# A change to a kernel

A Trainium2 kernel in Tile. Each change is traced through the code before it is run; then its result is given, and at the end why.

## The inputs

The reference program's inputs, by name, type and shape:

~~~text
x: float32 [16, 1024, 256]
adj: int32 [1024, 1024]
L0_gnn_W: float32 [256, 256]
L0_gnn_a: float32 [128]
L1_gnn_W: float32 [256, 256]
L1_gnn_a: float32 [512, 1]
L2_gnn_W: float32 [256, 256]
L2_gnn_a: float32 [4, 128]
L3_gnn_W: float32 [256, 256]
L3_gnn_a: float32 [512, 1]
~~~

## The kernel

This version passes the check below.

~~~python
from contextlib import ExitStack
import concourse.bass as bass
import concourse.tile as tile
from concourse import mybir
from concourse._compat import with_exitstack
from concourse.masks import make_identity
F32 = mybir.dt.float32
BF16 = mybir.dt.bfloat16
I32 = mybir.dt.int32
U8 = mybir.dt.uint8
AF = mybir.ActivationFunctionType
ALU = mybir.AluOpType
AX = mybir.AxisListType
PSUM = bass.MemoryType.PSUM
P = 128
EPS = 1e-5
SHIFT = 60.0
STREAMS = 4
WBUFS = 18
AFTER_FOUR = (-3, -2, -1, 0, 1, 1, 2, 2, 3, 3, 4, 4, 5, 5, 6, 6, 7, 8, 8, 10)
SOON = (0, 0, 1, 2, 3, 3, 4, 4, 5, 5, 5, 5, 6, 6, 7, 7, 8, 9, 9, 11)
AFTER_ONE = (0, 1, 2, 3, 4, 4, 5, 5, 6, 6, 7, 7, 8, 8, 9, 9, 10, 11, 11, 13)
LATE = (0, 0, 1, 1, 2, 2, 3, 3, 3, 3, 3, 3, 4, 4, 4, 4, 5, 6, 6, 8)
LAYERS = [
    (4, 0.2, 0, 0),
    (1, 0.2, 0, 0),
    (4, 0.2, 128, 1),
    (1, 0.01, 0, 1),
]
@with_exitstack
def kernel_body(ctx: ExitStack, tc: tile.TileContext, x, adj, ws, avs, out):
    nc = tc.nc
    B, N, F = x.shape
    C = N // P
    K = F // P
    HALF = C // 2
    const = ctx.enter_context(tc.tile_pool(name="const", bufs=1))
    ident = const.tile([P, P], F32, name="ident")
    make_identity(nc, ident)
    neghalf = const.tile([P, C], F32, name="neghalf")
    nc.gpsimd.memset(neghalf, -0.5)
    half1 = const.tile([P, 1], F32, name="half1")
    nc.gpsimd.memset(half1, 0.5)
    ones = const.tile([P, P], F32, name="ones")
    nc.gpsimd.memset(ones, 1.0)
    identb = const.tile([P, P], BF16, name="identb")
    masks = [const.tile([P, C, N], U8, name=f"mask{i}") for i in range(2)]
    wx = []
    for l, (H, _, _, _) in enumerate(LAYERS):
        wx.append(const.tile([P, K, F + 2 * H], F32, name=f"wx{l}"))
    nbias = [const.tile([P, 1], F32, name=f"nbias{l}") for l in range(len(LAYERS))]
    rbias = [const.tile([P, 1], F32, name=f"rbias{l}") for l in range(len(LAYERS))]
    cbias = [const.tile([P, 1], F32, name=f"cbias{l}") for l in range(len(LAYERS))]
    shift60 = const.tile([P, 1], F32, name="shift60")
    nc.gpsimd.memset(shift60, SHIFT)
    xpool = ctx.enter_context(tc.tile_pool(name="xpool", bufs=STREAMS))
    prep = ctx.enter_context(tc.tile_pool(name="prep", bufs=2))
    small = ctx.enter_context(tc.tile_pool(name="small", bufs=4))
    work = ctx.enter_context(tc.tile_pool(name="work", bufs=2))
    ps_g = ctx.enter_context(tc.tile_pool(name="ps_g", bufs=2, space=PSUM))
    ps_acc = ctx.enter_context(tc.tile_pool(name="ps_acc", bufs=2, space=PSUM))
    dram = ctx.enter_context(tc.tile_pool(name="dram", bufs=4, space=bass.MemoryType.DRAM))
    ps_p = ctx.enter_context(tc.tile_pool(name="ps_p", bufs=2, space=PSUM))
    L = len(LAYERS)
    steps = order_of_steps(B, L)
    xs = {}
    state = [dict() for _ in steps]
    def load_weights(l):
        nc.sync.dma_start(out=wx[l][:, :, 0:F], in_=ws[l].rearrange("(k p) f -> p k f", p=P))
    def weight_columns(l):
        H, slope, hs, _ = LAYERS[l]
        D = F // H
        st = {}
        def vectors():
            st["a"] = prep.tile([P, HALF, H, D], F32, name="e")
            for part in range(2):
                nc.sync.dma_start(
                    out=st["a"][:, part],
                    in_=bass.AP(tensor=avs[l].tensor, offset=avs[l].offset + part * D,
                                ap=[[0, P], [hs, H], [1, D]]),
                )
        def columns():
            for k in range(K):
                for part in range(2):
                    prod = st["a"][:, 2 + part]
                    nc.vector.tensor_mul(
                        prod, wx[l][:, k, 0:F].rearrange("p (h d) -> p h d", h=H),
                        st["a"][:, part])
                    nc.vector.tensor_reduce(
                        wx[l][:, k, F + part * H:F + (part + 1) * H], prod, AX.X, ALU.add)
            st["sq"] = small.tile([P, K, H], F32, name="sq", bufs=1)
            wd = wx[l][:, :, F + H:F + 2 * H]
            nc.vector.tensor_tensor(st["sq"], wd, wd, op=ALU.mult)
        def bound():
            pn = ps_p.tile([P, H], F32, name="pp")
            for k in range(K):
                nc.tensor.matmul(pn, lhsT=ones, rhs=st["sq"][:, k, :], start=(k == 0),
                                 stop=(k == K - 1))
            top = small.tile([P, 1], F32, name="top", bufs=1)
            nc.vector.tensor_reduce(top, pn, AX.X, ALU.max)
            nc.gpsimd.tensor_tensor(top, top, half1, op=ALU.pow)
            nc.gpsimd.tensor_scalar(cbias[l], top, 16.01, None, op0=ALU.mult)
            nc.gpsimd.tensor_scalar(nbias[l], top, -16.01 * slope, None, op0=ALU.mult)
            nc.gpsimd.tensor_scalar(rbias[l], top, -16.01 * (1.0 - slope), SHIFT,
                                    op0=ALU.mult, op1=ALU.add)
        return vectors, columns, bound
    def mask_block(jc):
        st = {}
        def fetch_block():
            st["raw"] = work.tile([P, C, P], I32, name="w", bufs=WBUFS)
            nc.scalar.dma_start(out=st["raw"], in_=adj.rearrange("(c p) j -> p c j", p=P)[
                :, :, jc * P:(jc + 1) * P])
        def sign():
            st["sgn"] = work.tile([P, 2, C, P], BF16, name="w", bufs=WBUFS)
            nc.vector.tensor_scalar(st["sgn"][:, 0], st["raw"], -1.0, 1.0, op0=ALU.max,
                                    op1=ALU.min)
        def turn():
            pm = st["pm"] = ps_acc.tile([P, C, P], BF16, name="acc")
            for c in range(C):
                nc.tensor.transpose(pm[:, c, :], st["sgn"][:, 0, c, :], identb)
        def mask():
            pm = st["pm"].rearrange("p c i -> p (c i)")
            nc.vector.tensor_scalar(masks[0][:, jc, :], pm, 0.0, None, op0=ALU.is_gt)
            nc.scalar.activation(masks[1][:, jc, :], pm, AF.Square)
        return fetch_block, sign, turn, mask
    def load(b):
        xs[b] = xpool.tile([P, C, F], F32, name="x")
        nc.sync.dma_start(out=xs[b], in_=x[b].rearrange("(c p) f -> p c f", p=P))
    def preparation(n):
        b, l = steps[n]
        H, slope, _, _ = LAYERS[l]
        D = F // H
        st = state[n]
        def stats(half):
            if half == 0:
                st["bn"] = small.tile([P, C, 6], F32, name="bn")
            bn = st["bn"]
            for c in range(half * HALF, (half + 1) * HALF):
                nc.vector.bn_stats(bn[:, c, :], xs[b][:, c, :])
            if half == 1:
                m0, s0, m1, s1 = (bn[:, :, i] for i in (1, 2, 4, 5))
                rstd = st["rstd"] = small.tile([P, C], F32, name="rstd")
                shift = st["shift"] = small.tile([P, C], F32, name="shift")
                dev = small.tile([P, C], F32, name="dev")
                nc.gpsimd.tensor_tensor(dev, m0, m1, op=ALU.subtract)
                nc.gpsimd.tensor_tensor(dev, dev, dev, op=ALU.mult)
                nc.gpsimd.tensor_scalar(dev, dev, 0.25, EPS, op0=ALU.mult, op1=ALU.add)
                nc.gpsimd.tensor_tensor(rstd, s0, s1, op=ALU.add)
                nc.gpsimd.tensor_scalar(rstd, rstd, 1.0 / F, None, op0=ALU.mult)
                nc.gpsimd.tensor_tensor(rstd, rstd, dev, op=ALU.add)
                nc.gpsimd.tensor_tensor(rstd, rstd, neghalf, op=ALU.pow)
                nc.gpsimd.tensor_tensor(shift, m0, m1, op=ALU.add)
                nc.gpsimd.tensor_tensor(shift, shift, rstd, op=ALU.mult)
                nc.gpsimd.tensor_scalar(shift, shift, -0.5, None, op0=ALU.mult)
        def normalise(half):
            xn = st["xn", half] = prep.tile([P, HALF, F], F32, name="xn")
            for q in range(HALF):
                c = half * HALF + q
                nc.scalar.activation(xn[:, q, :], xs[b][:, c, :], AF.Identity,
                                     bias=st["shift"][:, c:c + 1], scale=st["rstd"][:, c:c + 1])
        def transpose(half, k):
            if k == 0:
                st["hT", half] = prep.tile([P, K, HALF * P], F32, name="hT")
            pt = ps_p.tile([P, HALF, P], F32, name="pp")
            for q in range(HALF):
                nc.tensor.transpose(pt[:, q, :], st["xn", half][:, q, k * P:(k + 1) * P], ident)
            nc.scalar.activation(st["hT", half][:, k, :], pt.rearrange("p q i -> p (q i)"),
                                 AF.Relu)
        def project(c):
            if c == 0:
                st["whx"] = prep.tile([P, C, H, D + 1], F32, name="whx", bufs=3)
                st["sd"] = small.tile([P, C, 2 * H], F32, name="sd")
            whx = st["whx"]
            half, q = divmod(c, HALF)
            pw = ps_p.tile([P, F + 2 * H], F32, name="pp")
            for k in range(K):
                nc.tensor.matmul(pw, lhsT=st["hT", half][:, k, q * P:(q + 1) * P],
                                 rhs=wx[l][:, k, :], start=(k == 0), stop=(k == K - 1))
            nc.scalar.activation(whx[:, c, :, D], pw[:, F + H:F + 2 * H], AF.Exp, bias=nbias[l],
                                 scale=slope)
            nc.scalar.activation(st["sd"][:, c, :], pw[:, F:F + 2 * H], AF.Copy)
            if H == 1:
                nc.scalar.activation(whx[:, c, 0, 0:D], pw[:, 0:D], AF.Copy,
                                     scale=whx[:, c, 0, D:D + 1])
            else:
                nc.scalar.activation(whx[:, c, :, 0:D],
                                     pw[:, 0:F].rearrange("p (h d) -> p h d", h=H), AF.Copy)
                nc.gpsimd.tensor_tensor(whx[:, c, :, 0:D], whx[:, c, :, 0:D],
                                        whx[:, c, :, D:D + 1].to_broadcast([P, H, D]),
                                        op=ALU.mult)
        def factors():
            sd = st["sd"]
            rcol = st["rcol"] = small.tile([P, C, H], F32, name="rcol")
            nc.scalar.activation(rcol, sd[:, :, H:2 * H], AF.Exp, bias=rbias[l],
                                 scale=1.0 - slope)
            gcol = st["gcol"] = small.tile([P, C, H], F32, name="gcol")
            nc.scalar.activation(gcol, sd[:, :, 0:H], AF.Relu, bias=cbias[l])
            nc.scalar.activation(gcol, gcol, AF.Exp, bias=shift60, scale=-(1.0 - slope))
        def rows():
            pt = ps_p.tile([C * H, P], F32, name="pp")
            nc.tensor.transpose(pt, st["gcol"].rearrange("p c h -> p (c h)"), ident)
            gT = small.tile([C * H, P], F32, name="gT", bufs=2)
            nc.scalar.activation(gT, pt, AF.Copy)
            st["grow"] = dram.tile([H, C, P], F32, name="grow")
            nc.sync.dma_start(out=st["grow"].rearrange("h c i -> c h i"), in_=gT)
        out = [lambda: stats(0), lambda: stats(1), lambda: normalise(0), lambda: normalise(1)]
        for half in range(2):
            out += [lambda half=half, k=k: transpose(half, k) for k in range(K)]
            out += [lambda c=c: project(c) for c in range(half * HALF, (half + 1) * HALF)]
        out += [factors, rows, lambda: fetch_heads(n + 1), lambda: None]
        return [(at, piece) for at, piece in zip(agenda_of[n], out, strict=True)]
    def fetch(n, h):
        gs = state[n]["gs", h] = work.tile([P, N], F32, name="gs", bufs=2)
        nc.sync.dma_start(out=gs, in_=state[n]["grow"][h].rearrange("c i -> (c i)")
                          .partition_broadcast(P))
    def broadcast(n, h):
        g = state[n]["g", h] = ps_g.tile([P, N], F32, name="g")
        nc.scalar.activation(g, state[n]["gs", h], AF.Copy)
    def weights(n, h, jc):
        w = state[n]["w", h, jc] = work.tile([P, N], F32, name="w", bufs=WBUFS)
        nc.vector.scalar_tensor_tensor(w, state[n]["g", h], state[n]["rcol"][:, jc, h:h + 1],
                                       masks[LAYERS[steps[n][1]][3]][:, jc, :],
                                       op0=ALU.max, op1=ALU.mult)
    def aggregate(n, h, i0, per):
        H = LAYERS[steps[n][1]][0]
        D = F // H
        st = state[n]
        if h == 0 and i0 == 0:
            st["y"] = work.tile([P, C, H, D + 1], F32, name="y")
        acc = ps_acc.tile([P, per, D + 1], F32, name="acc")
        cols = P // 2 if H > 1 else P
        for q in range(per):
            for jc in range(C):
                for o in range((i0 + q) * P, (i0 + q + 1) * P, cols):
                    nc.tensor.matmul(acc[o % P:o % P + cols, q, :],
                                     lhsT=st["w", h, jc][:, o:o + cols],
                                     rhs=st["whx"][:, jc, h, :], start=(jc == 0),
                                     stop=(jc == C - 1))
        nc.scalar.activation(st["y"][:, i0:i0 + per, h, :], acc, AF.Copy)
    def finish(n):
        b, l = steps[n]
        H = LAYERS[l][0]
        D = F // H
        st = state[n]
        def views(half):
            s = slice(half * HALF, (half + 1) * HALF)
            return (xs[b][:, s, :].rearrange("p c (h d) -> p (c h) d", h=H),
                    st["y"][:, s, :, 0:D].rearrange("p c h d -> p (c h) d"),
                    st["r"][:, s, :].rearrange("p c h -> p (c h)"))
        def divide():
            st["r"] = small.tile([P, C, H], F32, name="r")
            nc.vector.reciprocal(st["r"], st["y"][:, :, :, D])
        def scaled(half):
            xh, yh, r = views(half)
            nc.gpsimd.tensor_tensor(yh, yh, r[:, :, None].to_broadcast([P, HALF * H, D]),
                                    op=ALU.mult)
            if l < L - 1:
                e = st["e", half] = prep.tile([P, HALF * H, D], F32, name="e")
                nc.gpsimd.tensor_scalar(e, yh, 0.0, -3.0e38, op0=ALU.min, op1=ALU.max)
        def exponential(half):
            if l < L - 1:
                nc.scalar.activation(st["e", half], st["e", half], AF.Exp)
        def add(half):
            xh, yh, r = views(half)
            if l < L - 1:
                e = st["e", half]
                nc.vector.scalar_tensor_tensor(e, e, -1.0, yh, op0=ALU.add, op1=ALU.max)
                nc.gpsimd.tensor_add(xh, xh, e)
                return
            nc.vector.scalar_tensor_tensor(xh, yh, 0.0, xh, op0=ALU.max, op1=ALU.add)
        def store(half):
            nc.sync.dma_start(
                out=out[b, half * HALF * P:(half + 1) * HALF * P, :].rearrange(
                    "(c p) f -> p c f", p=P), in_=xs[b][:, half * HALF:(half + 1) * HALF, :])
            if half == 1 and b + STREAMS < B:
                load(b + STREAMS)
        return [(0, divide), (0, lambda: scaled(0)), (1, lambda: scaled(1)),
                (1, lambda: exponential(0)), (2, lambda: exponential(1)),
                (2, lambda: add(0)), (3, lambda: add(1))] + (
                    [(4, lambda: store(0)), (4, lambda: store(1))] if l == L - 1 else [])
    def groups(n):
        if LAYERS[steps[n][1]][0] == 1:
            return [(0, i, 1) for i in range(C)]
        return [(h, i, HALF) for h in range(LAYERS[steps[n][1]][0]) for i in (0, HALF)]
    tiles = [(n, h, jc) for n, (b, l) in enumerate(steps) for h in range(LAYERS[l][0])
             for jc in range(C)]
    place = {t: i for i, t in enumerate(tiles)}
    done = {"tiles": 0, "g": 0, "gs": 0, "rows": 0, "free": 0, "prepared": 0}
    agenda = []
    def prepare(upto):
        while agenda and agenda[0][0] <= upto:
            _, n, piece, last = agenda.pop(0)
            piece()
            if last:
                done["prepared"] = n + 1
    def plan(n):
        new = preparation(n)
        agenda.extend((at, n, piece, i == len(new) - 1) for i, (at, piece) in enumerate(new))
        agenda.sort(key=lambda a: a[:2])
    def fetch_heads(below=0):
        done["rows"] = max(done["rows"], below)
        while done["gs"] < min(done["g"] + 2 * C, len(tiles)):
            n, h, _ = tiles[done["gs"]]
            if n >= done["rows"]:
                break
            fetch(n, h)
            done["gs"] += C
    def emit_tiles(upto, must=False):
        while done["tiles"] < min(upto, len(tiles)):
            i = done["tiles"]
            while done["g"] <= min(i + C // 2, len(tiles) - 1):
                n, h, _ = tiles[done["g"]]
                if n >= done["prepared"]:
                    if i < done["g"] or not must:
                        break
                    prepare(max(a[0] for a in agenda if a[1] == n))
                broadcast(n, h)
                done["g"] += C
                fetch_heads()
            if i >= done["g"]:
                return
            weights(*tiles[i])
            done["tiles"] += 1
    last, agenda_of = {}, []
    for n, (b, l) in enumerate(steps):
        free = 8 * (last[b % STREAMS] + 1) + (8 if l == 0 else 5) if b % STREAMS in last else -99
        last[b % STREAMS] = n
        start = 8 * (n - 2)
        before = [LAYERS[steps[max(n - i, 0)][1]][0] for i in (0, 1, 2)]
        if before[2] == 1:
            kind = SOON if before[:2] == [4, 1] else AFTER_ONE
        else:
            kind = SOON if l == 0 else AFTER_FOUR
        if free > start + kind[0]:
            kind = LATE
            start = max(free, agenda_of[-1][0] + 5)
        agenda_of.append([start + k for k in kind] if n > 1 else [-2] * 10 + [-1] * 10)
        if n > 2:
            was = agenda_of[n - 1]
            assert agenda_of[n][2] >= was[4] and agenda_of[n][3] >= was[10]
    ending = []
    later = {}
    with tc.manual_schedule():
        blocks = [mask_block(jc) for jc in range(C)]
        layer = [weight_columns(l) for l in range(L)]
        load(0)
        load_weights(0)
        layer[0][0]()
        for jc in range(C):
            blocks[jc][0]()
        load(1)
        nc.vector.tensor_copy(identb, ident)
        first = [piece for _, piece in preparation(0)]
        first[0]()
        first[1]()
        layer[0][1]()
        layer[0][2]()
        first[2]()
        first[3]()
        for jc in range(3):
            for piece in blocks[jc][1:]:
                piece()
        for i, jc in ((4, 3), (6, 4), (10, 5), (12, None), (14, None)):
            if jc is not None:
                blocks[jc][1]()
            first[i]()
            first[i + 1]()
            if i == 6:
                first[8]()
                first[9]()
            if jc is not None:
                blocks[jc][2]()
                blocks[jc][3]()
        for piece in first[16:]:
            piece()
        for jc in range(6, C):
            for piece in blocks[jc][1:]:
                piece()
        done["prepared"] = 1
        plan(1)
        planned = 2
        prepare(-2)
        emit_tiles(C, must=True)
        prepare(-1)
        for i in range(1, STREAMS):
            load_weights(i)
            if i > 1:
                load(i)
        for l, at in ((1, 1), (2, 8 * 3 + 5), (3, 8 * 5 + 5)):
            for i, piece in enumerate(layer[l]):
                later[at + i] = piece
        for n in range(len(steps)):
            for k, (h, i0, per) in enumerate(groups(n)):
                while planned < len(steps) and agenda_of[planned][0] <= 8 * n + k:
                    plan(planned)
                    planned += 1
                emit_tiles(place[n, h, C - 1] + 1, must=True)
                aggregate(n, h, i0, per)
                if i0 + per == C:
                    done["free"] = place[n, h, C - 1] + 1
                while ending and ending[0][0] <= k:
                    ending.pop(0)[1]()
                if 8 * n + k in later:
                    later[8 * n + k]()
                prepare(8 * n + k)
                ahead = 6 if per > 1 else 3
                emit_tiles(min(done["tiles"] + ahead, done["free"] + WBUFS))
            for _, piece in ending:
                piece()
            ending = finish(n)
        for _, piece in ending:
            piece()
def order_of_steps(B, L):
    depth = B // STREAMS * L
    one = [[(k // L * STREAMS + s, k % L) for k in range(depth)] for s in range(STREAMS)]
    turns = [0, 1, 2, 0, 3, 2] + [0, 1, 2, 3] * (depth - 4) + [1, 0, 3, 2, 1, 0, 3, 2, 1, 3]
    return [one[s].pop(0) for s in turns]
_OUT = ((16, 1024, 256), "float32")
def kernel(**inputs):
    import numpy as np
    import concourse.bacc as bacc
    from concourse.bass_utils import run_bass_kernel_spmd
    nc = bacc.Bacc("TRN2", target_bir_lowering=False, num_devices=1)
    arrays, aps = {}, {}
    for name, a in inputs.items():
        a = np.ascontiguousarray(a)
        arrays[f"in_{name}"] = a
        aps[name] = nc.dram_tensor(f"in_{name}", a.shape, mybir.dt.from_np(a.dtype),
                                   kind="ExternalInput").ap()
    out = nc.dram_tensor("out_0", _OUT[0], mybir.dt.from_np(np.dtype(_OUT[1])),
                         kind="ExternalOutput").ap()
    with tile.TileContext(nc) as tc:
        kernel_body(tc, aps["x"], aps["adj"], [aps[f"L{l}_gnn_W"] for l in range(4)],
                         [aps[f"L{l}_gnn_a"] for l in range(4)], out)
    r = run_bass_kernel_spmd(nc, [arrays], core_ids=[0])
    return r.results[0]["out_0"]
~~~

## The check

Each version is built for the chip and then run in the instruction-level simulator with its race detector on. The run must end, and the outputs must be finite and agree with the reference within bounds. A version can fail by a data race, a semaphore race, a deadlock, NaN or inf, wrong values, a read of memory that it has not written, or a refusal by the build. The simulator fills memory that was never written with NaN and refuses most reads of bytes that still belong to an earlier tile. Tile gives a tile its slot at its first write; tiles of one tag take their slots in the order in which the code first writes them, while other ready work may be reordered; a deadlock over slots is found when the kernel is built.

## Change 1, to the kernel above

~~~diff
--- before.py
+++ after.py
@@ -53,6 +53,7 @@
     cbias = [const.tile([P, 1], F32, name=f"cbias{l}") for l in range(len(LAYERS))]
     shift60 = const.tile([P, 1], F32, name="shift60")
     nc.gpsimd.memset(shift60, SHIFT)
+    warm = const.tile([P, 1], F32, name="warm")
     xpool = ctx.enter_context(tc.tile_pool(name="xpool", bufs=STREAMS))
     prep = ctx.enter_context(tc.tile_pool(name="prep", bufs=2))
     small = ctx.enter_context(tc.tile_pool(name="small", bufs=4))
@@ -65,16 +66,16 @@
     steps = order_of_steps(B, L)
     xs = {}
     state = [dict() for _ in steps]
-    def load_weights(l):
-        nc.sync.dma_start(out=wx[l][:, :, 0:F], in_=ws[l].rearrange("(k p) f -> p k f", p=P))
+    def load_weights(l, queue=nc.sync):
+        queue.dma_start(out=wx[l][:, :, 0:F], in_=ws[l].rearrange("(k p) f -> p k f", p=P))
     def weight_columns(l):
         H, slope, hs, _ = LAYERS[l]
         D = F // H
         st = {}
-        def vectors():
+        def vectors(queue=nc.sync):
             st["a"] = prep.tile([P, HALF, H, D], F32, name="e")
             for part in range(2):
-                nc.sync.dma_start(
+                queue.dma_start(
                     out=st["a"][:, part],
                     in_=bass.AP(tensor=avs[l].tensor, offset=avs[l].offset + part * D,
                                 ap=[[0, P], [hs, H], [1, D]]),
@@ -104,28 +105,38 @@
             nc.gpsimd.tensor_scalar(rbias[l], top, -16.01 * (1.0 - slope), SHIFT,
                                     op0=ALU.mult, op1=ALU.add)
         return vectors, columns, bound
-    def mask_block(jc):
+    pairs = {}
+    def mask_rows(c):
         st = {}
-        def fetch_block():
-            st["raw"] = work.tile([P, C, P], I32, name="w", bufs=WBUFS)
-            nc.scalar.dma_start(out=st["raw"], in_=adj.rearrange("(c p) j -> p c j", p=P)[
-                :, :, jc * P:(jc + 1) * P])
+        def fetch_rows():
+            st["raw"] = work.tile([P, N], I32, name="w", bufs=WBUFS)
+            nc.sync.dma_start(out=st["raw"], in_=adj[c * P:(c + 1) * P, :])
         def sign():
-            st["sgn"] = work.tile([P, 2, C, P], BF16, name="w", bufs=WBUFS)
+            st["sgn"] = work.tile([P, 2, N], BF16, name="w", bufs=WBUFS)
             nc.vector.tensor_scalar(st["sgn"][:, 0], st["raw"], -1.0, 1.0, op0=ALU.max,
                                     op1=ALU.min)
         def turn():
-            pm = st["pm"] = ps_acc.tile([P, C, P], BF16, name="acc")
-            for c in range(C):
-                nc.tensor.transpose(pm[:, c, :], st["sgn"][:, 0, c, :], identb)
-        def mask():
-            pm = st["pm"].rearrange("p c i -> p (c i)")
-            nc.vector.tensor_scalar(masks[0][:, jc, :], pm, 0.0, None, op0=ALU.is_gt)
-            nc.scalar.activation(masks[1][:, jc, :], pm, AF.Square)
-        return fetch_block, sign, turn, mask
-    def load(b):
+            if c < HALF:
+                if c % 2 == 0:
+                    pairs[c // 2] = ps_g.tile([P, 2, C, P], BF16, name="g")
+                pm = pairs[c // 2][:, c % 2]
+            else:
+                pm = ps_acc.tile([P, C, P], BF16, name="acc")
+            st["pm"] = pm
+            for jc in range(C):
+                nc.tensor.transpose(pm[:, jc, :], st["sgn"][:, 0, jc * P:(jc + 1) * P], identb)
+        def positive():
+            nc.vector.tensor_scalar(masks[0][:, :, c * P:(c + 1) * P], st["pm"], 0.0, None,
+                                    op0=ALU.is_gt)
+        def nonzero():
+            nc.scalar.activation(masks[1][:, :, c * P:(c + 1) * P], st["pm"], AF.Square)
+        return fetch_rows, sign, turn, positive, nonzero
+    def load(b, parts=1):
         xs[b] = xpool.tile([P, C, F], F32, name="x")
-        nc.sync.dma_start(out=xs[b], in_=x[b].rearrange("(c p) f -> p c f", p=P))
+        xb = x[b].rearrange("(c p) f -> p c f", p=P)
+        for i in range(parts):
+            q = slice(i * C // parts, (i + 1) * C // parts)
+            nc.sync.dma_start(out=xs[b][:, q], in_=xb[:, q])
     def preparation(n):
         b, l = steps[n]
         H, slope, _, _ = LAYERS[l]
@@ -137,21 +148,28 @@
             bn = st["bn"]
             for c in range(half * HALF, (half + 1) * HALF):
                 nc.vector.bn_stats(bn[:, c, :], xs[b][:, c, :])
-            if half == 1:
-                m0, s0, m1, s1 = (bn[:, :, i] for i in (1, 2, 4, 5))
-                rstd = st["rstd"] = small.tile([P, C], F32, name="rstd")
-                shift = st["shift"] = small.tile([P, C], F32, name="shift")
-                dev = small.tile([P, C], F32, name="dev")
-                nc.gpsimd.tensor_tensor(dev, m0, m1, op=ALU.subtract)
-                nc.gpsimd.tensor_tensor(dev, dev, dev, op=ALU.mult)
-                nc.gpsimd.tensor_scalar(dev, dev, 0.25, EPS, op0=ALU.mult, op1=ALU.add)
-                nc.gpsimd.tensor_tensor(rstd, s0, s1, op=ALU.add)
-                nc.gpsimd.tensor_scalar(rstd, rstd, 1.0 / F, None, op0=ALU.mult)
-                nc.gpsimd.tensor_tensor(rstd, rstd, dev, op=ALU.add)
-                nc.gpsimd.tensor_tensor(rstd, rstd, neghalf, op=ALU.pow)
-                nc.gpsimd.tensor_tensor(shift, m0, m1, op=ALU.add)
-                nc.gpsimd.tensor_tensor(shift, shift, rstd, op=ALU.mult)
-                nc.gpsimd.tensor_scalar(shift, shift, -0.5, None, op0=ALU.mult)
+            if n == 0:
+                combine(slice(half * HALF, (half + 1) * HALF), nc.vector)
+            elif half == 1:
+                combine(slice(0, C), nc.gpsimd)
+        def combine(q, engine):
+            bn = st["bn"]
+            m0, s0, m1, s1 = (bn[:, q, i] for i in (1, 2, 4, 5))
+            if q.start == 0:
+                st["rstd"] = small.tile([P, C], F32, name="rstd")
+                st["shift"] = small.tile([P, C], F32, name="shift")
+                st["dev"] = small.tile([P, C], F32, name="dev")
+            rstd, shift, dev = (st[i][:, q] for i in ("rstd", "shift", "dev"))
+            engine.tensor_tensor(dev, m0, m1, op=ALU.subtract)
+            engine.tensor_tensor(dev, dev, dev, op=ALU.mult)
+            engine.tensor_scalar(dev, dev, 0.25, EPS, op0=ALU.mult, op1=ALU.add)
+            engine.tensor_tensor(rstd, s0, s1, op=ALU.add)
+            engine.tensor_scalar(rstd, rstd, 1.0 / F, None, op0=ALU.mult)
+            engine.tensor_tensor(rstd, rstd, dev, op=ALU.add)
+            nc.gpsimd.tensor_tensor(rstd, rstd, neghalf[:, q], op=ALU.pow)
+            engine.tensor_tensor(shift, m0, m1, op=ALU.add)
+            engine.tensor_tensor(shift, shift, rstd, op=ALU.mult)
+            engine.tensor_scalar(shift, shift, -0.5, None, op0=ALU.mult)
         def normalise(half):
             xn = st["xn", half] = prep.tile([P, HALF, F], F32, name="xn")
             for q in range(HALF):
@@ -341,53 +359,69 @@
     ending = []
     later = {}
     with tc.manual_schedule():
-        blocks = [mask_block(jc) for jc in range(C)]
+        blocks = [mask_rows(c) for c in range(C)]
         layer = [weight_columns(l) for l in range(L)]
-        load(0)
-        load_weights(0)
-        layer[0][0]()
-        for jc in range(C):
-            blocks[jc][0]()
+        load(0, 2)
+        layer[0][0](nc.scalar)
+        load_weights(0, nc.scalar)
+        for c in range(C):
+            blocks[c][0]()
         load(1)
+        load_weights(1)
+        nc.scalar.activation(warm, half1, AF.Exp)
         nc.vector.tensor_copy(identb, ident)
         first = [piece for _, piece in preparation(0)]
+        turned, signed, masked = iter(range(C)), iter(range(C)), iter((0, 4, 5, 6, 1, 2, 3, 7))
+        def sign_and_mask(second=True):
+            c = next(signed, None)
+            if c is not None:
+                blocks[c][1]()
+                blocks[c][2]()
+            if second:
+                c = next(turned, None)
+                if c is not None:
+                    blocks[c][3]()
+        def other_mask(count):
+            for _ in range(count):
+                c = next(masked, None)
+                if c is not None:
+                    blocks[c][4]()
         first[0]()
         first[1]()
+        first[2]()
         layer[0][1]()
+        first[3]()
+        sign_and_mask(False)
         layer[0][2]()
-        first[2]()
-        first[3]()
-        for jc in range(3):
-            for piece in blocks[jc][1:]:
-                piece()
-        for i, jc in ((4, 3), (6, 4), (10, 5), (12, None), (14, None)):
-            if jc is not None:
-                blocks[jc][1]()
-            first[i]()
-            first[i + 1]()
-            if i == 6:
-                first[8]()
-                first[9]()
-            if jc is not None:
-                blocks[jc][2]()
-                blocks[jc][3]()
+        sign_and_mask()
+        for at in (4, 10):
+            first[at]()
+            first[at + 1]()
+            sign_and_mask()
+            first[at + 2]()
+            first[at + 3]()
+            sign_and_mask()
+            other_mask(1)
+            first[at + 4]()
+            first[at + 5]()
+            sign_and_mask()
+            other_mask(1)
         for piece in first[16:]:
             piece()
-        for jc in range(6, C):
-            for piece in blocks[jc][1:]:
-                piece()
+        sign_and_mask()
+        other_mask(C)
         done["prepared"] = 1
         plan(1)
         planned = 2
-        prepare(-2)
+        for _ in range(2):
+            agenda.pop(0)[2]()
         emit_tiles(C, must=True)
         prepare(-1)
-        for i in range(1, STREAMS):
+        for i in range(2, STREAMS):
             load_weights(i)
-            if i > 1:
-                load(i)
-        for l, at in ((1, 1), (2, 8 * 3 + 5), (3, 8 * 5 + 5)):
-            for i, piece in enumerate(layer[l]):
+            load(i)
+        for l, at in ((1, 1), (2, 8 * 3 + 3), (3, 8 * 5 + 3)):
+            for i, piece in zip((0, 1, 7), layer[l]):
                 later[at + i] = piece
         for n in range(len(steps)):
             for k, (h, i0, per) in enumerate(groups(n)):
~~~

### Trace

1. The hunks in order:
- `warm`: a new const tile [P,1] F32.
- `load_weights` and `vectors` take a queue argument.
- `mask_block(jc)` becomes `mask_rows(c)`. It loads row blocks of adj, uses tag "w" for `raw`/`sgn`, and puts the transposes for c<4 in ps_g tag "g" (pairs) and for c>=4 in ps_acc tag "acc". The mask is split into `positive` and `nonzero`.
- `load` gains `parts`.
- `stats` calls `combine`, per half on the vector engine for n==0, and whole on gpsimd otherwise.
- The prologue is reordered, with iterators `signed`, `turned`, `masked`.
- `prepare(-2)` becomes two pops, and `load_weights(1)` moves earlier.
- `later` uses offsets (0, 1, 7) with bases 1, 27, 43.

2. Is the SBUF total still legal with `warm`? In bytes per partition:
- const: 512+32+4+512+256+16384+8352+48+4 = 26104
- xpool: 32768
- prep: 8192+8192+8192+24960 = 49536
- work: 73728+8192+16640 = 98560
- small: 768+3·128+1024+512+512+512+1024+32+4 = 4772

The old sum is 211740 and the Trainium skill's usable figure is about 208 KiB, so about 1,200 bytes remain. Rounding each [P,1] tile up to 32 bytes costs under 500. `warm` adds 4 to 32. It fits.

3. Is the mask the same matrix? Before, `pm[j, c, i]` was adj[cP+i, jcP+j], stored in `masks[..][:, jc, :]`. Now raw[p, j] = adj[cP+p, j]. The transpose of columns `jc * P:(jc + 1) * P` gives pm[j, jc, p], stored at `masks[0][:, :, c * P:(c + 1) * P]`. For c=3, jc=5 this is masks[j, 5, 384+p] = adj[384+p, 640+j], the same element. Both sides are [128, 8, 128]. All eight c cover all 1024 columns.

4. PSUM fit. `[P, 2, C, P]` BF16 is 2·8·128·2 = 4096 bytes, equal to `g` [P, 1024] F32. Each `c % 2` half is exactly 2048 bytes, one bank, so no transpose output crosses a bank. The acc tile is 2048 bytes. The banks are still 4+2+2 = 8. The transposes write their input dtype, as the skill's PSUM page allows. They do not accumulate, so cleared bits harm nothing.

5. Are the iterators exhausted exactly, and is any `st["pm"]` read before its turn? By hand:
- call 1 (False): sign0, turn0
- call 2: sign1, turn1, pos0
- at=4: sign2, turn2, pos1; then sign3, turn3, pos2, nonzero0; then sign4, turn4, pos3, nonzero4
- at=10: sign5, turn5, pos4; then sign6, turn6, pos5, nonzero5; then sign7, turn7, pos6, nonzero6
- tail: pos7, then nonzero 1, 2, 3, 7

Every positive and nonzero follows its own turn. Sixteen mask writes fill both masks.

6. Can acc slots deadlock? Slots go 4, 5, then 6 reuses 4's slot and 7 reuses 5's. Before turn6 the code has issued pos4 and nonzero4. Before turn7 it has issued pos5 and nonzero5. The order `(0, 4, 5, 6, 1, 2, 3, 7)` is exactly what supplies this. The first aggregate tiles come after pos7 and nonzero7.

7. Can ps_g deadlock? pair0 and pair1 take both slots. The first `broadcast` happens in `emit_tiles(C, must=True)`, after `other_mask(C)` has issued nonzero 1, 2, 3 and after pos0..3. No broadcast occurs earlier, because `first[18]` only fetches gs. All waits point backward in program order.

8. Bank conflicts: nonzero4 on the scalar engine is issued before pos4 on the vector engine, both reading one acc bank. The skill's PSUM page says even two reads collide, but Tile orders any pair of engines in the same bank of a tensor. Turn1 writes the other bank of pair0 from the one pos0 reads. Closed.

9. Tag "w": raw0..7 and then sgn0..7 are 16 first writes of 18 slots. The weights that follow reuse slots whose readers (sign, turn) are already issued. `sgn[:, 1]` is never read.

10. `combine` for n=0. Half 0 allocates `rstd`, `shift`, `dev` because `q.start == 0`, and half 1 with slice(4,8) reuses them through `st`. Normalise(0) reads columns 0..3, which half 0 wrote. `neghalf[:, q]` is [P,4], matching. Pow stays on gpsimd; all vector operands are SBUF and start at partition 0. For n>0, slice(0,C) also allocates. `dev` keeps its tag and 4 slots.

11. Prologue reads. `load(0, 2)` writes both halves of xs[0] before `first[0]`. The wx[0] and a-vector DMAs on the scalar queue precede `layer[0][1]`. `layer[0][2]` writes nbias[0] before `first[6]`, the first project. `warm` reads `half1`, memset earlier, and nobody reads `warm`. The pieces 4..15 are each called once by the two `at` rounds: 4–9 and 10–15.

12. The two pops. `plan(1)` leaves twenty entries for n=1, and the pops run stats(0) and stats(1). Neither is last. `prepare(-1)` runs the other eighteen in order and sets prepared=2. xs[1] was loaded. Loads of x 2 and 3 and weights 2 and 3 remain in the loop, and weights 1 come earlier.

13. Does the later bound read come too late? Each step has 8 groups, so every index 8n+k occurs.
- Layer 1: bound at 8. Its first user is n=3: free = 13 > 8−3, so LATE starts at 13 and projects at 15.
- Layer 2: bound at 34. Its first user is n=6; n=5 starts at 29, so n=6 starts at max(37, 34) = 37.
- Layer 3: bound at 50. Its first user is n=10, with free = 61.

`later` runs before `prepare` at the same index, and the forced `prepare` in `emit_tiles` is called only when the tile of a step not yet prepared is needed now. Each bias is written first.

14. `sq` has one slot and now lives seven groups: layer 1 from 2 to 8, layer 2 from 28 to 34, layer 3 from 44 to 50. None overlap. The "e" tile is still released after columns, one group after vectors.

15. Weighing: no fault was found. The riskiest new access is the borrowing of "g" and "acc" slots for masks; `other_mask(1)` in the order `(0, 4, 5, 6, ...)` before turn6 and turn7, and `other_mask(C)` before `emit_tiles`, close it. The second riskiest, the delayed bound, is closed by 8<13, 34<37 and 50<61. A pass is forecast.

Verdict before the run: it passes the check (chance of passing: 88 in 100).

### Result

The version passed the check. It also gave the right result on a Trainium2 chip.

## Why change 1 passed

A near version deadlocked:

~~~text
DeadlockException: Deadlock detected!
Tile acc_348 (needed by I-349, InstMatmult from kernel.py::127) is waiting for a slot of tag 'acc' (without tag= or offset=, a tile's tag is its name) of pool 'ps_acc' (bufs=2); all of that tag's slots are held by acc_296, acc_322.
If the tiles on a line above must be live at the same time, raise bufs= for their tag or give some of them another tag.
  line 466, in kernel: with tile.TileContext(nc) as tc:
~~~

From that version to this one:

~~~diff
--- before.py
+++ after.py
@@ -372,5 +372,5 @@
         nc.vector.tensor_copy(identb, ident)
         first = [piece for _, piece in preparation(0)]
-        turned, signed, masked = iter(range(C)), iter(range(C)), iter(range(C))
+        turned, signed, masked = iter(range(C)), iter(range(C)), iter((0, 4, 5, 6, 1, 2, 3, 7))
         def sign_and_mask(second=True):
             c = next(signed, None)
~~~

The fragile place is the third first write of tag "acc". `turn` gives row blocks 4 and 5 the two `ps_acc` slots, so block 6 needs block 4's slot back. That slot is free only after both readers of block 4, `positive` and `nonzero`.

The Square pass is issued by `other_mask(1)`, one block per call, in the order of `masked`. With `iter((0, 4, 5, 6, 1, 2, 3, 7))` the two calls of the round at 4 issue blocks 0 and 4, and the first call of the round at 10, after block 6's turn, issues 5. Block 4 is thus fully read before block 6's transposes, and block 5 before block 7's.

The near version differs only in `iter(range(C))`. There the two calls issue blocks 0 and 1, and block 4's Square comes only in `other_mask(C)`, written after block 6's transposes. The message fits: `acc_348` waits for a slot while `acc_296` and `acc_322` hold both. Line 127 is the transpose in `turn`, whose first two "acc" tiles are blocks 4 and 5, so the tile that waits is block 6.

The first half of the deciding rule is that inside `tc.manual_schedule()` each engine issues its instructions in the order written. The two runs, which differ only in the order in which the blocks' second readers are issued, bear out the second half, that a slot returns only after all its readers.

Tag "g" is safe by another line: `other_mask(C)` precedes the first `broadcast`, reached through `emit_tiles(C, must=True)`.

The trace in hindsight. The forecast was right. Steps 5 and 6 decided it: they list the calls by hand and name the tuple `(0, 4, 5, 6, 1, 2, 3, 7)` as what frees blocks 4 and 5 before turn6 and turn7. The near run confirms that this tuple carries the pass.

One number in step 13 is false: it says that n=3 projects at 15. `LATE` puts its first two transposes at 13 + 2 = 15 and its first project at 13 + 3 = 16, so the bound at 8 still comes first. The other numbers hold when recounted: 211740 bytes and about 1,200 left; 16 first writes of "w" in 18 slots; bounds at 8, 34 and 50 against starts of 13, 37 and 61.

The run settles the doubts over slots of "g", "acc" and "sq" and over the later bound in the simulator. The chip run gave the right result.

To carry over. Inside `tc.manual_schedule()`, when a tile of a two-slot tag gains a second reader issued through a separate iterator, list the calls by hand and check that both readers of the oldest tile are issued before the tag's third first write.
